# Attention mask pipeline: VectorE pos/compare/neg steps interleaved across pairs, and ScalarE compares run four pairs ahead of the evacuation

A Trainium2 kernel in raw Bass, reviewed for correctness before it was run.

## The reference

~~~python
import numpy as np
import jax
import jax.numpy as jnp
def _softmax(x, axis=-1):
    return jax.nn.softmax(x, axis=axis)
def _gelu(x):
    return jax.nn.gelu(x, approximate=True)
def _silu(x):
    return jax.nn.silu(x)
def _sigmoid(x):
    return jax.nn.sigmoid(x)
def _layernorm(x, axis=-1, eps=1e-5):
    m = jnp.mean(x, axis=axis, keepdims=True)
    v = jnp.var(x, axis=axis, keepdims=True)
    return (x - m) / jnp.sqrt(v + eps)
def _scatter_add(tgt, idx, src, axis=0):
    return tgt.at[idx].add(src)
def _segment_sum(src, seg, n):
    return jax.ops.segment_sum(src, seg, n)
kernel_name = 'mk_adj_resnorm_d1_adj_1024_4cbaf3'
def setup_inputs(seed: int = 0):
    np.random.seed(seed)
    _w = jnp.asarray
    def _rec_inputs():
        import jax
        import jax.numpy as jnp
        _gk = jax.random.key(seed)
        x = -0.0002928 + 1 * jax.random.normal(jax.random.fold_in(_gk, 1), (4096, 1024), jnp.float32)
        _w = (1.0 + jnp.arange(4096, dtype=jnp.float32)) ** -0.5
        _w = _w / _w.mean()
        _pij = jnp.clip(0.0078125 * _w[:, None] * _w[None, :], 0.0, 1.0)
        _a = jax.random.uniform(jax.random.fold_in(_gk, 2), (4096, 4096)) < _pij
        _af = _a.astype(jnp.float32)
        adj = _af
        return x, adj
    x, adj = _rec_inputs()
    def _L0_gnn_setup():
        import jax, jax.numpy as jnp
        import numpy as np
        N = 4096
        D_IN = 1024
        H = 16
        DH = D_IN // H
        ALPHA = 0.2
        MASK_VAL = -65500.0
        key = jax.random.key(seed)
        ks = jax.random.split(key, 7)
        x = jax.random.normal(ks[0], (N, D_IN), dtype=jnp.float32)
        adj = jax.random.randint(ks[1], (N, N), 0, 2).astype(jnp.float32)
        s = 1.0 / np.sqrt(D_IN)
        W_seq = jax.random.normal(ks[2], (D_IN, D_IN), dtype=jnp.float32) * s
        a1 = jax.random.normal(ks[3], (DH,), dtype=jnp.float32) / np.sqrt(DH)
        a2 = jax.random.normal(ks[4], (DH,), dtype=jnp.float32) / np.sqrt(DH)
        W_out = jax.random.normal(ks[5], (D_IN, D_IN), dtype=jnp.float32) * s
        b_out = jax.random.normal(ks[6], (D_IN,), dtype=jnp.float32) * 0.01
        return {'x': x, 'adj': adj, 'W_seq': W_seq, 'a1': a1, 'a2': a2, 'W_out': W_out, 'b_out': b_out}
    _L0_gnn_all = _L0_gnn_setup()
    _L0_gnn_in = {k: v for k, v in _L0_gnn_all.items() if k in ('W_seq', 'a1', 'a2', 'W_out', 'b_out', )}
    del _L0_gnn_all
    return {
        "x": x,
        "adj": adj,
        "L0_gnn_W_seq": _L0_gnn_in["W_seq"],
        "L0_gnn_a1": _L0_gnn_in["a1"],
        "L0_gnn_a2": _L0_gnn_in["a2"],
        "L0_gnn_W_out": _L0_gnn_in["W_out"],
        "L0_gnn_b_out": _L0_gnn_in["b_out"],
    }
def reference(x, adj, L0_gnn_W_seq, L0_gnn_a1, L0_gnn_a2, L0_gnn_W_out, L0_gnn_b_out):
    import jax
    import jax.numpy as jnp
    def _L0_gnn_ref(x, adj, W_seq, a1, a2, W_out, b_out):
        import jax, jax.numpy as jnp
        import numpy as np
        N = 4096
        D_IN = 1024
        H = 16
        DH = D_IN // H
        ALPHA = 0.2
        MASK_VAL = -65500.0
        seq = (x @ W_seq).reshape(N, H, DH)
        score1 = jnp.einsum('nhd,d->hn', seq, a1)
        score2 = jnp.einsum('nhd,d->hn', seq, a2)
        scores = score1[:, :, None] + score2[:, None, :]
        scores = jax.nn.leaky_relu(scores, negative_slope=ALPHA)
        scores = scores + (1.0 - adj)[None, :, :] * MASK_VAL
        attn = jax.nn.softmax(scores, axis=-1)
        hidden = jnp.einsum('hij,jhd->ihd', attn, seq).reshape(N, D_IN)
        hidden = hidden @ W_out + b_out
        return jax.nn.elu(hidden)
    x = _layernorm(x + _L0_gnn_ref(x, adj, L0_gnn_W_seq, L0_gnn_a1, L0_gnn_a2, L0_gnn_W_out, L0_gnn_b_out), axis=-1)
    return x
_drawn_inputs = setup_inputs
def setup_inputs(seed=0):
    import zlib
    import numpy as np
    out = dict(_drawn_inputs(seed))
    spreads = {}
    factors = {'L0_gnn_b_out': 6.155}
    for name, (base, spread) in spreads.items():
        noise = np.random.default_rng([zlib.crc32(name.encode()), seed]).standard_normal(out[name].shape)
        drawn = base * np.exp(spread * noise) if base else spread * noise
        out[name] = jnp.asarray(drawn.astype(out[name].dtype))
    for name, factor in factors.items():
        out[name] = (out[name] * factor).astype(out[name].dtype)
    return out
~~~

## The kernel before

This version passed the check below.

~~~python
import math
from contextlib import ExitStack
import concourse.bass as bass
from concourse import mybir
F32 = mybir.dt.float32
F16 = mybir.dt.float16
BF16 = mybir.dt.bfloat16
F8 = mybir.dt.float8e4
U8 = mybir.dt.uint8
I8 = mybir.dt.int8
U16 = mybir.dt.uint16
ALU = mybir.AluOpType
ACT = mybir.ActivationFunctionType
AX = mybir.AxisListType
P = 128
N, D, H = 4096, 1024, 16
DH = D // H
NT = N // P
KT = D // P
HALF = D // 2
HH = H // 2
BLK = 8
BN = BLK * P
NB = N // BN
G = H * NB
NQ = NT // 2
V1 = DH + 1
V2 = 2 * V1
CT = NT // NB
EPS = 1e-5
W_SCALE = 256.0
H_SCALE = 16.0
V_SCALE = 2.0 ** 15
MASK_ONE = 64.0
CMP_SLOTS = 4
SLOT = [q % 3 for q in range(NQ - 1)] + [1]
LAST_USE = [max(p - NQ for p in range(NQ + q) if SLOT[p % NQ] == SLOT[q]) for q in range(NQ)]
RS = 9
DMA = 16
def build(nc, x, adj, w_seq, a1, a2, w_out, b_out, out):
    seq_d = nc.dram_tensor("seq_d", (N, D), F32).ap()
    hid_d = nc.dram_tensor("hid_d", (N, D), F32).ap()
    wo_d = nc.dram_tensor("wo_d", (2, KT, P, D), F16).ap()
    s1_d = nc.dram_tensor("s1_d", (H * NT, P), F32).ap()
    x_t = x.rearrange("(t p) c -> t p c", p=P)
    adj_t = adj.rearrange("(t p) c -> t p c", p=P)
    out_t = out.rearrange("(t p) c -> t p c", p=P)
    seq_st = seq_d.rearrange("(t p) c -> t p c", p=P)
    hid_t = hid_d.rearrange("(t p) c -> t p c", p=P)
    seq_ld = seq_d.rearrange("(b t p) (h d) -> h b p t d", p=P, t=CT, d=DH)
    hid_st = hid_d.rearrange("(b t p) (h d) -> h b p t d", p=P, t=BLK, d=DH)
    s1_g = s1_d.rearrange("(g t) p -> g (t p)", t=BLK)
    ctx = ExitStack()
    with ctx:
        def sb(name, shape, dt, c=None):
            return (c or ctx).enter_context(nc.sbuf_tensor(name, shape, dt))
        def sem(name):
            return ctx.enter_context(nc.semaphore(name))
        ident_f = sb("ident_f", [P, P], F32)
        ph13 = ExitStack()
        adjT = sb("adjT", [P, NT, N], U8, ph13)
        s1 = sb("s1", [P, H, NT], F32, ph13)
        s2 = sb("s2", [P, H, NT], F32, ph13)
        stat = sb("stat", [P, 2, H], F32, ph13)
        stat_r = sb("stat_r", [P, 2, H], F32, ph13)
        ph1 = ExitStack()
        ident_b = sb("ident_b", [P, P], BF16, ph1)
        w_hi = sb("w_hi", [P, KT, D], F16, ph1)
        w_lo = sb("w_lo", [P, KT, D], F16, ph1)
        xin = sb("xin", [P, 2, D], F32, ph1)
        xT_hi = sb("xT_hi", [P, 2, D], F16, ph1)
        xT_lo = sb("xT_lo", [P, 2, D], F16, ph1)
        seq_o = sb("seq_o", [P, D], F32, ph1)
        prod = sb("prod", [P, HALF], F32, ph1)
        adj_in = sb("adj_in", [P, 2, N], BF16, ph1)
        a_row = sb("a_row", [P, 2, DH], F32, ph1)
        smax = sb("smax", [P, H, NT], F32, ph1)
        degree = sb("degree", [P, 2], F32, ph1)
        lonely = sb("lonely", [P, 1], F32, ph1)
        ph1.close()
        ph3 = ExitStack()
        ns2, rowA = s2, s1
        rowC = sb("rowC", [P, H, NT], F32, ph3)
        colB = sb("colB", [P, 2, H, NT], F32, ph3)
        rhs = sb("rhs", [P, 2, NT, 2, V2], F16, ph3)
        s1row = sb("s1row", [P, 2, BN], F32, ph3)
        cmp = sb("cmp", [P, CMP_SLOTS, 2, BN], U8, ph3)
        pos = sb("pos", [P, 3, 2, BN], U8, ph3)
        neg = sb("neg", [P, 3, 2, BN], U8, ph3)
        stage = sb("stage", [P, CT, DH], F32, ph3)
        vbuf = sb("vbuf", [P, CT, V1], F32, ph3)
        mix = sb("mix", [P, BLK, V2], F32, ph3)
        vcol = sb("vcol", [P, 2, CT], F32, ph3)
        den = sb("den", [P, 3, BLK], F32, ph3)
        amax = sb("amax", [P, H], F32, ph3)
        ginv = sb("ginv", [P, H], F32, ph3)
        ph3.close()
        tmpa = rhs[:, 0, 0:4 * H * NT // V2 // 2 + 2, :, :].rearrange("p a b c -> p (a b c)")[
            :, 0:4 * H * NT].bitcast(F32).rearrange("p (r h t) -> p r h t", r=2, t=NT)
        w_raw = adjT[:, NT - KT:NT, :].bitcast(F32)
        wo_raw = adjT[:, 0:4, 3 * N // 4:N].bitcast(F32)
        wo_part = [adjT[:, 4 + 2 * i:6 + 2 * i, 3 * N // 4:N].bitcast(F16) for i in range(2)]
        s1T = cmp[:, :, :, :].rearrange("p a b c -> p (a b c)")[:, 0:4 * 4 * P].bitcast(F32)\
            .rearrange("p (k c) -> p k c", k=4)
        ph13.close()
        ph4 = ExitStack()
        o_w = sb("o_w", [P, 2, KT, D], F16, ph4)
        o_hi, o_lo = o_w[:, 0, :, :], o_w[:, 1, :, :]
        hin = sb("hin", [P, 2, D], F32, ph4)
        xres = sb("xres", [P, 2, D], F32, ph4)
        b_row = sb("b_row", [P, D], F32, ph4)
        hT_hi = sb("hT_hi", [P, 2, D], F16, ph4)
        hT_lo = sb("hT_lo", [P, 2, D], F16, ph4)
        zbuf = sb("zbuf", [P, 2, D], F32, ph4)
        ebuf = sb("ebuf", [P, 2, D], F32, ph4)
        ybuf = sb("ybuf", [P, 2, D], F32, ph4)
        bnst = sb("bnst", [P, 2, 6], F32, ph4)
        mv = sb("mv", [P, 2], F32, ph4)
        nmr = sb("nmr", [P, 2, 2], F32, ph4)
        rstd = sb("rstd", [P, 2], F32, ph4)
        minus_half = sb("minus_half", [P, 1], F32, ph4)
        ph4.close()
        ps = ctx.enter_context(nc.psum_tensor("ps", [P, 8, HALF], F32))
        xT_ps = ps[:, 0:2, :].rearrange("p a c -> p (a c)")
        adjT_ps = [ps[:, 2 + b, :].bitcast(BF16).rearrange("p (g c) -> p g c", c=P) for b in range(2)]
        proj_ps = [ps[:, 4 + b, :] for b in range(4)]
        names = """ident_made a_loaded w_hi_made w_split
            degree_made lonely_made adj_fixed xT_written xhi_made xlo_made adjT_written adjT_act
            adjT_dve proj_written seq_copied seq_reduced prod_made score_made
            stat_made stat_reduced ginv_made expin_made exp_made s1T_written s1T_copied
            s1_stored cmp_act cmp_dve pos_made neg_made pos_used neg_used rhs_step
            bank_ready bank_free mixA_made parts_added den_made den_step hout_made hid_stored stage_loaded
            wo_read wo_step wo_stored wo_loaded b_loaded
            half_made hT_written hhi_made hlo_made o_written
            z_made e_in_made e_made y_made y2_made bn_made mv_made rstd_made nmr_made yn_made
            """.split()
        s = type("Sems", (), {n: sem(n) for n in names})
        x_loaded, adj_loaded, seq_stored, s1row_loaded, hin_loaded, \
            xres_loaded, o_stored = ([sem(f"{n}_{u}") for u in range(2)] for n in (
                "x_loaded", "adj_loaded", "seq_stored", "s1row_loaded", "hin_loaded", "xres_loaded", "o_stored"))
        w_loaded = [sem(f"w_loaded_{k}") for k in range(KT)]
        tally = {e: sem(e + "_tally") for e in ("sp", "act", "dve", "pe")}
        def wait_alone(eng, name, semaphore, value):
            eng.wait_ge(semaphore, value)
            eng.sem_inc(tally[name], 1)
        def row_loads(g, slot):
            return (g - slot) * (DMA // 2) + DMA
        block = ctx.enter_context(nc.Block())
        @block.sync
        def _(sp):
            sp.dma_start(a_row[:, 0, :], a1.partition_broadcast(P)).then_inc(s.a_loaded, DMA)
            sp.dma_start(a_row[:, 1, :], a2.partition_broadcast(P)).then_inc(s.a_loaded, DMA)
            for k in range(KT):
                sp.dma_start(w_raw[:, k, :], w_seq[k * P:(k + 1) * P, :]).then_inc(w_loaded[k], DMA)
                if k < 2:
                    sp.dma_start(xin[:, k, :], x_t[k, :, :]).then_inc(x_loaded[k], DMA)
            def load_x(r0, r1):
                with sp.Fori(r0, r1) as r:
                    for u in range(2):
                        sp.wait_ge(s.xT_written, 2 * r + u - 1)
                        sp.dma_start(xin[:, u, :], x_t[2 * r + u, :, :]).then_inc(x_loaded[u], DMA)
            load_x(1, 3 * NT // 8)
            sp.wait_ge(s.wo_stored, 2 * KT * DMA)
            load_x(3 * NT // 8, NT // 2)
            sp.wait_ge(s.s1T_copied, 1)
            sp.dma_start(s1_d.rearrange("(k r) c -> r k c", r=P), s1T).then_inc(s.s1_stored, DMA)
            for n in range(2):
                sp.wait_ge(seq_stored[n], (NT + 1) * DMA)
            def load_stage(head, part):
                sp.dma_start(stage[:, :, :], seq_ld[head, part, :, :, :]).then_inc(s.stage_loaded, DMA)
            sp.wait_ge(s.s1T_written, 1)
            load_stage(0, 0)
            sp.wait_ge(s.s1_stored, DMA)
            def load_row(g, slot):
                sp.dma_start(s1row[:, slot, :], s1_g[g, :].partition_broadcast(P)).then_inc(s1row_loaded[slot], DMA)
            load_row(0, 0)
            load_row(1, 1)
            for c in range(1, NB + 1):
                sp.wait_ge(s.rhs_step, RS * c)
                load_stage(c // NB, c % NB)
            def store_hidden(head, part, g):
                sp.wait_ge(s.hout_made, g + 1)
                sp.dma_start(hid_st[head, part, :, :, :], mix[:, :, 0:DH]).then_inc(s.hid_stored, DMA)
            def next_row(g, slot):
                wait_alone(sp, "sp", s.cmp_act, (g + 1) * (NT * 3 // 4))
                wait_alone(sp, "sp", s.cmp_dve, (g + 1) * (NT // 4))
                load_row(g + 2, slot)
            with sp.Fori(0, H - 2) as hd:
                for b in range(NB):
                    g, c = hd * NB + b, b + 5
                    store_hidden(hd, b, g)
                    next_row(g, b % 2)
                    sp.wait_ge(s.rhs_step, RS * (g + 5))
                    load_stage(hd + c // NB, c % NB)
            for g in range(G - 2 * NB, G - 1):
                store_hidden(g // NB, g % NB, g)
                if g + 2 < G:
                    next_row(g, g % 2)
                if g + 5 < G:
                    sp.wait_ge(s.rhs_step, RS * (g + 5))
                    load_stage((g + 5) // NB, (g + 5) % NB)
            sp.wait_ge(s.neg_made, NQ * G)
            sp.dma_start(o_w[:, :, :, :], wo_d.rearrange("i k p c -> p i k c")).then_inc(s.wo_loaded, DMA)
            sp.dma_start(b_row[:, :], b_out.partition_broadcast(P)).then_inc(s.b_loaded, DMA)
            def load_out(t, u):
                sp.dma_start(hin[:, u, :], hid_t[t, :, :]).then_inc(hin_loaded[u], DMA)
                sp.dma_start(xres[:, u, :], x_t[t, :, :]).then_inc(xres_loaded[u], DMA)
            load_out(0, 0)
            load_out(1, 1)
            store_hidden(H - 1, NB - 1, G - 1)
            sp.wait_ge(s.hid_stored, G * DMA)
            with sp.Fori(1, NT // 2) as r:
                for u in range(2):
                    sp.wait_ge(s.hT_written, 2 * r + u - 1)
                    sp.wait_ge(s.y_made, 2 * r + u - 1)
                    load_out(2 * r + u, u)
            for u in range(2):
                sp.wait_ge(o_stored[u], (NT // 2 + 1) * DMA)
        @block.gpsimd
        def _(pool):
            for i, m in enumerate((ident_b, ident_f)):
                nc.gpsimd.memset(m[:, :], 0.0).then_inc(s.ident_made, 1)
                pool.wait_ge(s.ident_made, 2 * i + 1)
                nc.gpsimd.affine_select(out=m[:, :], in_=m[:, :], compare_op=ALU.not_equal, fill=1.0,
                                        base=0, pattern=[[-1, P]], channel_multiplier=1)\
                    .then_inc(s.ident_made, 1)
            def load_adj(r0, r1):
                with pool.Fori(r0, r1) as r:
                    for u in range(2):
                        pool.wait_ge(s.adjT_written, 4 * (2 * r + u - 1))
                        pool.dma_start(adj_in[:, u, :], adj_t[2 * r + u, :, :]).then_inc(adj_loaded[u], DMA)
            for u in range(2):
                pool.dma_start(adj_in[:, u, :], adj_t[u, :, :]).then_inc(adj_loaded[u], DMA)
            for k in range(KT):
                pool.dma_start(wo_raw, w_out[k * P:(k + 1) * P, :].rearrange("p (a c) -> p a c", a=4))\
                    .then_inc(s.wo_read, DMA)
                load_adj(k + 1, k + 2)
                pool.wait_ge(s.wo_read, (k + 1) * DMA)
                nc.gpsimd.tensor_scalar(wo_raw, wo_raw, W_SCALE, None, ALU.mult).then_inc(s.wo_step, 1)
                pool.wait_ge(s.wo_step, 3 * k + 1)
                if k:
                    pool.wait_ge(s.wo_stored, 2 * k * DMA)
                hi, lo = (w.rearrange("p i (a c) -> p i a c", a=2) for w in wo_part)
                whole = wo_raw.rearrange("p (i a) c -> p i a c", a=2)
                nc.gpsimd.tensor_copy(hi, whole).then_inc(s.wo_step, 1)
                pool.wait_ge(s.wo_step, 3 * k + 2)
                nc.gpsimd.tensor_tensor(lo, whole, hi, ALU.subtract).then_inc(s.wo_step, 1)
                pool.wait_ge(s.wo_step, 3 * k + 3)
                for i, part in enumerate(wo_part):
                    pool.dma_start(wo_d[i, k, :, :].rearrange("p (a c) -> p a c", a=2), part)\
                        .then_inc(s.wo_stored, DMA)
            load_adj(KT + 1, NT // 2)
            pool.wait_ge(s.stat_made, 2)
            nc.gpsimd.partition_all_reduce(stat_r[:, :, :], stat[:, :, :], P, bass.bass_isa.ReduceOp.max)\
                .then_inc(s.stat_reduced, 1)
            pool.wait_ge(s.exp_made, 3)
            pool.wait_ge(s.ginv_made, 2)
            def chunk(c, head, part, par):
                pool.wait_ge(s.stage_loaded, (c + 1) * DMA)
                if not isinstance(c, int):
                    pool.wait_ge(s.bank_ready, BLK * NB * (head - 1))
                ts = bass.ds(part * CT, CT)
                nc.gpsimd.tensor_tensor(vcol[:, :, :], colB[:, :, head, ts],
                                        ginv[:, bass.ds(head, 1)].unsqueeze(2).to_broadcast([P, 2, CT]),
                                        ALU.mult).then_inc(s.rhs_step, 1)
                pool.wait_ge(s.rhs_step, RS * c + 1)
                for br in range(2):
                    n = RS * c + 1 + 4 * br
                    nc.gpsimd.tensor_tensor(vbuf[:, :, 0:DH], stage[:, :, :],
                                            vcol[:, br, :].unsqueeze(2).to_broadcast([P, CT, DH]),
                                            ALU.mult).then_inc(s.rhs_step, 1)
                    nc.gpsimd.tensor_copy(vbuf[:, :, DH], colB[:, br, head, ts]).then_inc(s.rhs_step, 1)
                    pool.wait_ge(s.rhs_step, n + 2)
                    nc.gpsimd.tensor_copy(rhs[:, par, ts, br, 0:V1], vbuf[:, :, :]).then_inc(s.rhs_step, 1)
                    pool.wait_ge(s.rhs_step, n + 3)
                    nc.gpsimd.tensor_tensor(rhs[:, par, ts, br, V1:V2], vbuf[:, :, :],
                                            rhs[:, par, ts, br, 0:V1], ALU.subtract)\
                        .then_inc(s.rhs_step, 1)
                    pool.wait_ge(s.rhs_step, n + 4)
            for c in range(NB):
                chunk(c, 0, c, 0)
            def combine(g):
                pool.wait_ge(s.bank_free, BLK * (g + 2))
                both = mix[:, :, 0:DH]
                nc.gpsimd.tensor_tensor(both, both, mix[:, :, V1:V1 + DH], ALU.add)\
                    .then_inc(s.parts_added, 1)
                pool.wait_ge(s.parts_added, g + 1)
                pool.wait_ge(s.den_made, g + 1)
                nc.gpsimd.tensor_tensor(both, both,
                                        den[:, 2, :].unsqueeze(2).to_broadcast([P, BLK, DH]), ALU.mult)\
                    .then_inc(s.hout_made, 1)
            for b in range(NB):
                chunk(b + NB, 1, b, 1)
                combine(b)
            with pool.Fori(1, H - 1) as hd:
                par = (hd + 1) % 2
                for b in range(NB):
                    chunk((hd + 1) * NB + b, hd + 1, b, par)
                    combine(hd * NB + b)
            for b in range(NB):
                combine((H - 1) * NB + b)
            pool.wait_ge(s.hid_stored, G * DMA)
            nc.gpsimd.memset(minus_half[:, :], -0.5).then_inc(s.half_made, 1)
            pool.wait_ge(s.half_made, 1)
            with pool.Fori(0, NT // 2) as r:
                for u in range(2):
                    t = 2 * r + u
                    pool.wait_ge(s.mv_made, 2 * t + 2)
                    nc.gpsimd.tensor_tensor(rstd[:, u:u + 1], mv[:, 1:2], minus_half[:, :], ALU.pow)\
                        .then_inc(s.rstd_made, 1)
        @block.scalar
        def _(act):
            for k in range(KT):
                act.wait_ge(w_loaded[k], DMA)
                nc.scalar.activation(w_hi[:, k, :], w_raw[:, k, :], ACT.Copy, scale=W_SCALE)\
                    .then_inc(s.w_hi_made, 1)
            def degrees(t, r, u):
                act.wait_ge(adj_loaded[u], (r + 1) * DMA)
                nc.scalar.activation(adj_in[:, u, :], adj_in[:, u, :], ACT.Copy,
                                     accum_out=degree[:, u:u + 1]).then_inc(s.degree_made, 1)
            def x_high(t, u):
                act.wait_ge(s.xT_written, t + 1)
                nc.scalar.activation(xT_hi[:, u, :], xT_ps, ACT.Copy).then_inc(s.xhi_made, 1)
            def adj_copy(t, g):
                act.wait_ge(s.adjT_written, 4 * t + g + 1)
                nc.scalar.activation(adjT[:, 8 * g:8 * g + 8, bass.ds(t * P, P)], adjT_ps[0],
                                     ACT.Copy).then_inc(s.adjT_act, 1)
            def seq_copy(t, u, n):
                act.wait_ge(s.proj_written, 2 * t + n + 1)
                act.wait_ge(s.seq_reduced, 2 * t + n + 1)
                act.wait_ge(seq_stored[n], (t + 1) * DMA)
                nc.scalar.activation(seq_o[:, n * HALF:(n + 1) * HALF], proj_ps[2 * u + n],
                                     ACT.Copy, scale=1.0 / W_SCALE).then_inc(s.seq_copied, 1)
                act.wait_ge(s.seq_copied, 2 * t + n + 1)
                act.dma_start(seq_st[t, :, n * HALF:(n + 1) * HALF],
                              seq_o[:, n * HALF:(n + 1) * HALF]).then_inc(seq_stored[n], DMA)
            def project_tile(t, r, u, more):
                adj_copy(t, 0)
                seq_copy(t, u, 0)
                adj_copy(t, 2)
                if more:
                    x_high(t + 1, 1 - u)
                    degrees(t + 1, r + u, 1 - u)
                seq_copy(t, u, 1)
            x_high(0, 0)
            degrees(0, 0, 0)
            with act.Fori(0, NT // 2 - 1) as r:
                for u in range(2):
                    project_tile(2 * r + u, r, u, True)
            for u in range(2):
                project_tile(NT - 2 + u, NT // 2 - 1, u, u == 0)
            act.wait_ge(s.s1T_written, 1)
            for n in range(2):
                act.wait_ge(seq_stored[n], (NT + 1) * DMA)
            nc.scalar.activation(s1T, ps[:, 0, :].rearrange("p (k c) -> p k c", k=4), ACT.Copy)\
                .then_inc(s.s1T_copied, 1)
            act.wait_ge(s.expin_made, 2)
            nc.scalar.activation(rowA[:, :, :], rowA[:, :, :], ACT.Exp).then_inc(s.exp_made, 1)
            nc.scalar.activation(rowC[:, :, :], rowC[:, :, :], ACT.Exp).then_inc(s.exp_made, 1)
            act.wait_ge(s.expin_made, 4)
            nc.scalar.activation(colB[:, :, :, :], colB[:, :, :, :], ACT.Exp).then_inc(s.exp_made, 1)
            act.wait_ge(s.s1_stored, DMA)
            def compare(slot_row, head, j, slot, jj):
                nc.scalar.activation(cmp[:, slot, jj, :].bitcast(I8), s1row[:, slot_row, :], ACT.Sign,
                                     scale=-1.0, bias=ns2[:, head, j:j + 1]).then_inc(s.cmp_act, 1)
            def pairs(g, head, slot_row, qs):
                for q in qs:
                    if q == 0:
                        act.wait_ge(s1row_loaded[slot_row], row_loads(g, slot_row))
                    if not (isinstance(g, int) and g == 0 and q < CMP_SLOTS):
                        wait_alone(act, "act", s.pos_made, NQ * g + q - CMP_SLOTS + 1)
                    compare(slot_row, head, 2 * q, q % CMP_SLOTS, 0)
                    if q % 2 == 0:
                        compare(slot_row, head, 2 * q + 1, q % CMP_SLOTS, 1)
            def evacuate(g, head, part):
                if not isinstance(g, int) or g > 0:
                    act.wait_ge(s.hid_stored, g * DMA)
                for k in range(BLK):
                    act.wait_ge(s.bank_ready, BLK * g + k + 1)
                    nc.scalar.activation(mix[:, k, :], ps[:, k, 0:V2], ACT.Copy,
                                         scale=rowA[:, head, bass.ds(part * BLK + k, 1)])\
                        .then_inc(s.mixA_made, 1)
            act.wait_ge(s.exp_made, 3)
            act.wait_ge(s.ginv_made, 1)
            pairs(0, 0, 0, (0, 1))
            pairs(0, 0, 0, range(2, NQ))
            pairs(1, 0, 1, (0, 1))
            evacuate(0, 0, 0)
            with act.Fori(0, H - 1) as hd:
                for b in range(1, NB + 1):
                    g = hd * NB + b
                    h_, b_ = hd + b // NB, b % NB
                    pairs(g, h_, b % 2, range(2, NQ))
                    pairs(g + 1, hd + (b + 1) // NB, (b + 1) % 2, (0, 1))
                    evacuate(g, h_, b_)
            for g in range(G - NB + 1, G):
                pairs(g, H - 1, g % 2, range(2, NQ))
                if g + 1 < G:
                    pairs(g + 1, H - 1, (g + 1) % 2, (0, 1))
                evacuate(g, H - 1, g % NB)
            def hidden_high(t, u):
                act.wait_ge(s.hT_written, t + 1)
                nc.scalar.activation(hT_hi[:, u, :], xT_ps, ACT.Copy, scale=H_SCALE).then_inc(s.hhi_made, 1)
            def output_tile(t, u, more):
                if more:
                    hidden_high(t + 1, 1 - u)
                act.wait_ge(s.e_in_made, t + 1)
                nc.scalar.activation(ebuf[:, u, :], ebuf[:, u, :], ACT.Exp).then_inc(s.e_made, 1)
                act.wait_ge(s.nmr_made, t + 1)
                nc.scalar.activation(ybuf[:, u, :], ybuf[:, u, :], ACT.Identity,
                                     scale=rstd[:, u:u + 1], bias=nmr[:, u, 0:1]).then_inc(s.yn_made, 1)
                act.wait_ge(s.yn_made, t + 1)
                act.dma_start(out_t[t, :, :], ybuf[:, u, :]).then_inc(o_stored[u], DMA)
            hidden_high(0, 0)
            with act.Fori(0, NT // 2 - 1) as r:
                for u in range(2):
                    output_tile(2 * r + u, u, True)
            for u in range(2):
                output_tile(NT - 2 + u, u, u == 0)
        @block.vector
        def _(dve):
            nc.vector.sem_inc(s.seq_reduced, 2)
            for n in range(2):
                nc.vector.sem_inc(seq_stored[n], DMA)
            for k in range(KT):
                dve.wait_ge(s.w_hi_made, k + 1)
                nc.vector.scalar_tensor_tensor(out=w_lo[:, k, :], in0=w_raw[:, k, :], scalar=W_SCALE,
                                               in1=w_hi[:, k, :], op0=ALU.mult, op1=ALU.subtract)\
                    .then_inc(s.w_split, 1)
            dve.wait_ge(s.a_loaded, 2 * DMA)
            def fix_adj(t, u):
                dve.wait_ge(s.degree_made, t + 1)
                nc.vector.tensor_scalar(lonely[:, :], degree[:, u:u + 1], 0.0, None, ALU.is_equal)\
                    .then_inc(s.lonely_made, 1)
                dve.wait_ge(s.lonely_made, t + 1)
                nc.vector.tensor_scalar(adj_in[:, u, :], adj_in[:, u, :], lonely[:, 0:1], MASK_ONE,
                                        ALU.max, ALU.mult).then_inc(s.adj_fixed, 1)
            def x_low(t, u):
                dve.wait_ge(s.xhi_made, t + 1)
                nc.vector.tensor_tensor(xT_lo[:, u, :], xT_ps, xT_hi[:, u, :], ALU.subtract)\
                    .then_inc(s.xlo_made, 1)
            def adj_copy(t, g):
                dve.wait_ge(s.adjT_written, 4 * t + g + 1)
                nc.vector.tensor_copy(adjT[:, 8 * g:8 * g + 8, bass.ds(t * P, P)], adjT_ps[1])\
                    .then_inc(s.adjT_dve, 1)
            def scores(t, n):
                dve.wait_ge(s.seq_copied, 2 * t + n + 1)
                half = seq_o[:, n * HALF:(n + 1) * HALF].rearrange("p (h d) -> p h d", d=DH)
                pr = prod[:, :].rearrange("p (h d) -> p h d", d=DH)
                hs = slice(n * HH, (n + 1) * HH)
                for v, dst in ((0, s1), (1, s2)):
                    i = 4 * t + 2 * n + v
                    nc.vector.tensor_tensor(pr, half, a_row[:, v, :].unsqueeze(1)
                                            .to_broadcast([P, HH, DH]), ALU.mult).then_inc(s.prod_made, 1)
                    dve.wait_ge(s.prod_made, i + 1)
                    nc.vector.tensor_reduce(dst[:, hs, bass.ds(t, 1)].rearrange("p h o -> p (h o)"),
                                            pr, AX.X, ALU.add).then_inc(s.score_made, 1)
                    dve.wait_ge(s.score_made, i + 1)
                nc.vector.tensor_reduce(smax[:, hs, bass.ds(t, 1)].rearrange("p h o -> p (h o)"),
                                        half, AX.X, ALU.max, apply_absolute_value=True)\
                    .then_inc(s.seq_reduced, 1)
            def project_tile(t, u, more):
                adj_copy(t, 1)
                scores(t, 0)
                adj_copy(t, 3)
                if more:
                    x_low(t + 1, 1 - u)
                    fix_adj(t + 1, 1 - u)
                scores(t, 1)
            x_low(0, 0)
            fix_adj(0, 0)
            with dve.Fori(0, NT // 2 - 1) as r:
                for u in range(2):
                    project_tile(2 * r + u, u, True)
            for u in range(2):
                project_tile(NT - 2 + u, u, u == 0)
            dve.wait_ge(s.seq_reduced, 2 * NT + 2)
            dve.wait_ge(s.score_made, 4 * NT)
            nc.vector.tensor_reduce(stat[:, 0, :], s2[:, :, :], AX.X, ALU.max).then_inc(s.stat_made, 1)
            nc.vector.tensor_reduce(stat[:, 1, :], smax[:, :, :], AX.X, ALU.max).then_inc(s.stat_made, 1)
            dve.wait_ge(s.stat_reduced, 1)
            dve.wait_ge(s.s1T_written, 1)
            for n in range(2):
                dve.wait_ge(seq_stored[n], (NT + 1) * DMA)
            top = stat_r[:, 0, :].unsqueeze(2).to_broadcast([P, H, NT])
            nc.vector.tensor_scalar(amax[:, :], stat_r[:, 1, :], 1e-30, None, ALU.max).then_inc(s.den_step, 1)
            nc.vector.tensor_tensor(tmpa[:, 0, :, :], s1[:, :, :], top, ALU.add).then_inc(s.den_step, 1)
            nc.vector.tensor_tensor(tmpa[:, 1, :, :], s2[:, :, :], top, ALU.subtract).then_inc(s.den_step, 1)
            dve.wait_ge(s.den_step, 3)
            nc.vector.tensor_scalar(rowA[:, :, :], tmpa[:, 0, :, :], 0.8, 0.0, ALU.mult, ALU.min)\
                .then_inc(s.expin_made, 1)
            nc.vector.tensor_scalar(rowC[:, :, :], tmpa[:, 0, :, :], -0.8, 0.0, ALU.mult, ALU.min)\
                .then_inc(s.expin_made, 1)
            nc.vector.tensor_scalar(colB[:, 0, :, :], tmpa[:, 1, :, :], math.log(V_SCALE), None, ALU.add)\
                .then_inc(s.expin_made, 1)
            nc.vector.tensor_scalar(colB[:, 1, :, :], tmpa[:, 1, :, :], 0.2, math.log(V_SCALE),
                                    ALU.mult, ALU.add).then_inc(s.expin_made, 1)
            nc.vector.tensor_scalar(ns2[:, :, :], s2[:, :, :], -1.0, None, ALU.mult).then_inc(s.ginv_made, 1)
            nc.vector.reciprocal(ginv[:, :], amax[:, :]).then_inc(s.ginv_made, 1)
            dve.wait_ge(s.exp_made, 3)
            nc.vector.sem_inc(s.bank_free, BLK)
            def masks(g, head, part, slot_row, qs):
                for q in qs:
                    cs, sl = q % CMP_SLOTS, SLOT[q]
                    start = isinstance(g, int) and g == 0
                    if q % 2 == 1:
                        if q == 1:
                            dve.wait_ge(s1row_loaded[slot_row], row_loads(g, slot_row))
                        if not (start and q < CMP_SLOTS):
                            dve.wait_ge(s.pos_made, NQ * g + q - CMP_SLOTS + 1)
                        nc.vector.tensor_scalar(cmp[:, cs, 1, :], s1row[:, slot_row, :],
                                                ns2[:, head, 2 * q + 1:2 * q + 2], MASK_ONE,
                                                ALU.is_gt, ALU.mult).then_inc(s.cmp_dve, 1)
                        dve.wait_ge(s.cmp_dve, NQ // 2 * g + q // 2 + 1)
                    dve.wait_ge(s.cmp_act, 3 * NQ // 2 * g + 3 * (q // 2) + 2 + q % 2)
                    last = LAST_USE[q]
                    if last == -1:
                        if not start:
                            dve.wait_ge(s.bank_ready, BLK * g)
                    elif not (start and last < 0):
                        dve.wait_ge(s.pos_used, (NQ - 1) * g + last + 1 + (last < 0))
                    a_ = adjT[:, 2 * q:2 * q + 2, bass.ds(part * BN, BN)].bitcast(U16)
                    nc.vector.tensor_tensor(pos[:, sl, :, :].bitcast(U16), a_, cmp[:, cs, :, :].bitcast(U16),
                                            ALU.bitwise_and).then_inc(s.pos_made, 1)
                    if last != -1 and not (start and last < 0):
                        dve.wait_ge(s.neg_used, (NQ - 1) * g + last + 1 + (last < 0))
                    dve.wait_ge(s.pos_made, NQ * g + q + 1)
                    nc.vector.tensor_tensor(neg[:, sl, :, :].bitcast(U16), a_, pos[:, sl, :, :].bitcast(U16),
                                            ALU.bitwise_xor).then_inc(s.neg_made, 1)
            def evacuate(g, head, part):
                for k in range(BLK):
                    dve.wait_ge(s.mixA_made, BLK * g + k + 1)
                    nc.vector.scalar_tensor_tensor(out=mix[:, k, :], in0=ps[:, k, V2:2 * V2],
                                                   scalar=rowC[:, head, bass.ds(part * BLK + k, 1)],
                                                   in1=mix[:, k, :], op0=ALU.mult, op1=ALU.add)\
                        .then_inc(s.bank_free, 1)
                dve.wait_ge(s.bank_free, BLK * (g + 2))
                if not (isinstance(g, int) and g == 0):
                    dve.wait_ge(s.hout_made, g)
                nc.vector.tensor_tensor(den[:, 0, :], mix[:, :, DH], mix[:, :, V1 + DH], ALU.add)\
                    .then_inc(s.den_step, 1)
                dve.wait_ge(s.den_step, 2 * g + 4)
                nc.vector.reciprocal(den[:, 1, :], den[:, 0, :]).then_inc(s.den_step, 1)
                dve.wait_ge(s.den_step, 2 * g + 5)
                nc.vector.tensor_scalar(den[:, 2, :], den[:, 1, :], amax[:, bass.ds(head, 1)], None, ALU.mult)\
                    .then_inc(s.den_made, 1)
            masks(0, 0, 0, 0, range(0, NQ))
            masks(1, 0, 1, 1, (0, 1))
            evacuate(0, 0, 0)
            with dve.Fori(0, H - 1) as hd:
                for b in range(1, NB + 1):
                    g = hd * NB + b
                    h_, b_ = hd + b // NB, b % NB
                    masks(g, h_, b_, b % 2, range(2, NQ))
                    masks(g + 1, hd + (b + 1) // NB, (b + 1) % NB, (b + 1) % 2, (0, 1))
                    evacuate(g, h_, b_)
            for g in range(G - NB + 1, G):
                masks(g, H - 1, g % NB, g % 2, range(2, NQ))
                if g + 1 < G:
                    masks(g + 1, H - 1, (g + 1) % NB, (g + 1) % 2, (0, 1))
                evacuate(g, H - 1, g % NB)
            dve.wait_ge(s.b_loaded, DMA)
            for u in range(2):
                nc.vector.sem_inc(o_stored[u], DMA)
            def hidden_low(t, u):
                dve.wait_ge(s.hhi_made, t + 1)
                nc.vector.scalar_tensor_tensor(out=hT_lo[:, u, :], in0=xT_ps, scalar=H_SCALE,
                                               in1=hT_hi[:, u, :], op0=ALU.mult, op1=ALU.subtract)\
                    .then_inc(s.hlo_made, 1)
            def output_tile(t, r, u, more):
                if more:
                    hidden_low(t + 1, 1 - u)
                for n in range(2):
                    cs = slice(n * HALF, (n + 1) * HALF)
                    dve.wait_ge(s.o_written, 2 * t + n + 1)
                    nc.vector.scalar_tensor_tensor(out=zbuf[:, u, cs], in0=proj_ps[2 * u + n],
                                                   scalar=1.0 / (W_SCALE * H_SCALE), in1=b_row[:, cs],
                                                   op0=ALU.mult, op1=ALU.add).then_inc(s.z_made, 1)
                dve.wait_ge(s.z_made, 2 * t + 2)
                nc.vector.tensor_scalar(ebuf[:, u, :], zbuf[:, u, :], 0.0, None, ALU.min)\
                    .then_inc(s.e_in_made, 1)
                dve.wait_ge(s.e_in_made, t + 1)
                dve.wait_ge(xres_loaded[u], (r + 1) * DMA)
                nc.vector.scalar_tensor_tensor(out=zbuf[:, u, :], in0=zbuf[:, u, :], scalar=0.0,
                                               in1=xres[:, u, :], op0=ALU.max, op1=ALU.add)\
                    .then_inc(s.y_made, 1)
                dve.wait_ge(s.y_made, t + 1)
                dve.wait_ge(s.e_made, t + 1)
                dve.wait_ge(o_stored[u], (r + 1) * DMA)
                nc.vector.scalar_tensor_tensor(out=ybuf[:, u, :], in0=ebuf[:, u, :], scalar=-1.0,
                                               in1=zbuf[:, u, :], op0=ALU.add, op1=ALU.add)\
                    .then_inc(s.y2_made, 1)
                dve.wait_ge(s.y2_made, t + 1)
                for n in range(2):
                    nc.vector.bn_stats(bnst[:, n, :], ybuf[:, u, n * HALF:(n + 1) * HALF])\
                        .then_inc(s.bn_made, 1)
                wait_alone(dve, "dve", s.bn_made, 2 * t + 2)
                nc.vector.bn_aggr(mv[:, :], bnst[:, :, :]).then_inc(s.mv_made, 1)
                dve.wait_ge(s.mv_made, 2 * t + 1)
                nc.vector.tensor_scalar(mv[:, 1:2], mv[:, 1:2], EPS, None, ALU.add).then_inc(s.mv_made, 1)
                dve.wait_ge(s.rstd_made, t + 1)
                nc.vector.scalar_tensor_tensor(out=nmr[:, u, 0:1], in0=mv[:, 0:1], scalar=-1.0,
                                               in1=rstd[:, u:u + 1], op0=ALU.mult, op1=ALU.mult)\
                    .then_inc(s.nmr_made, 1)
            hidden_low(0, 0)
            with dve.Fori(0, NT // 2 - 1) as r:
                for u in range(2):
                    output_tile(2 * r + u, r, u, True)
            for u in range(2):
                output_tile(NT - 2 + u, NT // 2 - 1, u, u == 0)
        @block.tensor
        def _(pe):
            pe.wait_ge(s.ident_made, 4)
            def transpose_rows(src, done):
                for k in range(KT):
                    last = nc.tensor.transpose(xT_ps[:, k * P:(k + 1) * P], src[:, k * P:(k + 1) * P],
                                               ident_f[:, :])
                last.then_inc(done, 1)
            def project(bank, lhs_hi, lhs_lo, r_hi, r_lo, n):
                cs = slice(n * HALF, (n + 1) * HALF)
                for k in range(KT):
                    hi, lo = lhs_hi[:, k * P:(k + 1) * P], lhs_lo[:, k * P:(k + 1) * P]
                    nc.tensor.matmul(proj_ps[bank], hi, r_hi[:, k, cs], start=(k == 0), stop=False)
                    nc.tensor.matmul(proj_ps[bank], hi, r_lo[:, k, cs], start=False, stop=False)
                    last = nc.tensor.matmul(proj_ps[bank], lo, r_hi[:, k, cs], start=False,
                                            stop=(k == KT - 1))
                return last
            def transpose_x(t, r, u):
                pe.wait_ge(x_loaded[u], (r + 1) * DMA)
                transpose_rows(xin[:, u, :], s.xT_written)
            def transpose_adj(t, u, g):
                for i in range(8):
                    j = 8 * g + i
                    last = nc.tensor.transpose(adjT_ps[g % 2][:, i, :],
                                               adj_in[:, u, j * P:(j + 1) * P], ident_b[:, :])
                last.then_inc(s.adjT_written, 1)
            def project_tile(t, r, u, more):
                pe.wait_ge(s.adj_fixed, t + 1)
                pe.wait_ge(s.xlo_made, t + 1)
                transpose_adj(t, u, 0)
                transpose_adj(t, u, 1)
                project(2 * u, xT_hi[:, u, :], xT_lo[:, u, :], w_hi, w_lo, 0).then_inc(s.proj_written, 1)
                pe.wait_ge(s.adjT_act, 2 * t + 1)
                transpose_adj(t, u, 2)
                pe.wait_ge(s.adjT_dve, 2 * t + 1)
                transpose_adj(t, u, 3)
                if more:
                    transpose_x(t + 1, r + u, 1 - u)
                project(2 * u + 1, xT_hi[:, u, :], xT_lo[:, u, :], w_hi, w_lo, 1).then_inc(s.proj_written, 1)
            transpose_x(0, 0, 0)
            pe.wait_ge(s.w_split, KT)
            with pe.Fori(0, NT // 2 - 1) as r:
                for u in range(2):
                    project_tile(2 * r + u, r, u, True)
            for u in range(2):
                project_tile(NT - 2 + u, NT // 2 - 1, u, u == 0)
            pe.wait_ge(s.seq_reduced, 2 * NT + 2)
            for k in range(4):
                last = nc.tensor.transpose(ps[:, 0, k * P:(k + 1) * P],
                                           s1[:, 4 * k:4 * k + 4, :].rearrange("p h t -> p (h t)"),
                                           ident_f[:, :])
            last.then_inc(s.s1T_written, 1)
            pe.wait_ge(s.s1T_copied, 1)
            pe.wait_ge(s.seq_copied, 2 * NT)
            def mm(k, m, sl, jj, par, j, br, start, stop):
                return nc.tensor.matmul(ps[:, k, br * V2:(br + 1) * V2],
                                        m[:, sl, jj, k * P:(k + 1) * P].bitcast(F8),
                                        rhs[:, par, j, br, :], start=start, stop=stop,
                                        skip_group_check=True)
            with pe.Fori(0, H // 2) as hp:
                for par in range(2):
                    with pe.Fori(0, NB) as b:
                        g = (2 * hp + par) * NB + b
                        for q in range(NQ - 1):
                            sl = SLOT[q]
                            if q % (NQ // NB) == 0:
                                wait_alone(pe, "pe", s.rhs_step,
                                           RS * (NB * (2 * hp + par) + q * NB // NQ + 1))
                            wait_alone(pe, "pe", s.pos_made, NQ * g + q + 1)
                            for jj in range(2):
                                for k in range(BLK):
                                    if q == 0 and jj == 0:
                                        wait_alone(pe, "pe", s.bank_free, BLK * g + k + 1)
                                    last = mm(k, pos, sl, jj, par, 2 * q + jj, 0, q == 0 and jj == 0, False)
                            last.then_inc(s.pos_used, 1)
                            wait_alone(pe, "pe", s.neg_made, NQ * g + q + 1)
                            for jj in range(2):
                                for k in range(BLK):
                                    last = mm(k, neg, sl, jj, par, 2 * q + jj, 1, False, False)
                            last.then_inc(s.neg_used, 1)
                        q, sl = NQ - 1, SLOT[NQ - 1]
                        wait_alone(pe, "pe", s.neg_made, NQ * g + q + 1)
                        for k in range(BLK):
                            for jj in range(2):
                                mm(k, pos, sl, jj, par, 2 * q + jj, 0, False, False)
                            for jj in range(2):
                                last = mm(k, neg, sl, jj, par, 2 * q + jj, 1, False, jj == 1)
                            last.then_inc(s.bank_ready, 1)
            def transpose_hidden(t, r, u):
                pe.wait_ge(hin_loaded[u], (r + 1) * DMA)
                transpose_rows(hin[:, u, :], s.hT_written)
            def output_tile(t, r, u, more):
                pe.wait_ge(s.hlo_made, t + 1)
                project(2 * u, hT_hi[:, u, :], hT_lo[:, u, :], o_hi, o_lo, 0).then_inc(s.o_written, 1)
                if more:
                    transpose_hidden(t + 1, r + u, 1 - u)
                project(2 * u + 1, hT_hi[:, u, :], hT_lo[:, u, :], o_hi, o_lo, 1).then_inc(s.o_written, 1)
            pe.wait_ge(s.bank_free, BLK * (G + 1))
            transpose_hidden(0, 0, 0)
            pe.wait_ge(s.wo_loaded, DMA)
            with pe.Fori(0, NT // 2 - 1) as r:
                for u in range(2):
                    output_tile(2 * r + u, r, u, True)
            for u in range(2):
                output_tile(NT - 2 + u, NT // 2 - 1, u, u == 0)
_INS = ["x", "adj", "L0_gnn_W_seq", "L0_gnn_a1", "L0_gnn_a2", "L0_gnn_W_out", "L0_gnn_b_out"]
def kernel(**inputs):
    import numpy as _np
    import concourse.bacc as _bacc
    from concourse.bass_utils import run_bass_kernel_spmd as _run
    nc = _bacc.Bacc("TRN2", target_bir_lowering=False, num_devices=1)
    arrays, args = {}, []
    for name in _INS:
        a = _np.ascontiguousarray(inputs[name])
        arrays[f"in_{name}"] = a
        args.append(nc.dram_tensor(f"in_{name}", a.shape, mybir.dt.from_np(a.dtype), kind="ExternalInput").ap())
    out = nc.dram_tensor("out", (N, D), F32, kind="ExternalOutput").ap()
    build(nc, *args, out)
    r = _run(nc, [arrays], core_ids=[0])
    return r.results[0]["out"]
~~~

## The change

The change keeps VectorE from stalling on its own results while it builds the masks. `make_pos` of one pair is followed by `compare` of the next odd pair and `make_neg` of the previous pair, so each wait on `pos_made` or `cmp_dve` falls on work issued earlier. ScalarE fills all four `cmp` slots of the next group before it evacuates the current one, so VectorE finds its compares ready when it comes back from `evacuate`. The arithmetic, semaphores and slot tables are unchanged.

~~~diff
--- before.py
+++ after.py
@@ -381,23 +381,23 @@
                                          scale=rowA[:, head, bass.ds(part * BLK + k, 1)])\
                         .then_inc(s.mixA_made, 1)
             act.wait_ge(s.exp_made, 3)
             act.wait_ge(s.ginv_made, 1)
-            pairs(0, 0, 0, (0, 1))
-            pairs(0, 0, 0, range(2, NQ))
-            pairs(1, 0, 1, (0, 1))
+            early, late = range(CMP_SLOTS), range(CMP_SLOTS, NQ)
+            pairs(0, 0, 0, range(NQ))
+            pairs(1, 0, 1, early)
             evacuate(0, 0, 0)
             with act.Fori(0, H - 1) as hd:
                 for b in range(1, NB + 1):
-                    g = hd * NB + b
-                    h_, b_ = hd + b // NB, b % NB
-                    pairs(g, h_, b % 2, range(2, NQ))
-                    pairs(g + 1, hd + (b + 1) // NB, (b + 1) % 2, (0, 1))
-                    evacuate(g, h_, b_)
+                    g, n = hd * NB + b, b + 1
+                    head, part = hd + b // NB, b % NB
+                    pairs(g, head, b % 2, late)
+                    pairs(g + 1, hd + n // NB, n % 2, early)
+                    evacuate(g, head, part)
             for g in range(G - NB + 1, G):
-                pairs(g, H - 1, g % 2, range(2, NQ))
+                pairs(g, H - 1, g % 2, late)
                 if g + 1 < G:
-                    pairs(g + 1, H - 1, (g + 1) % 2, (0, 1))
+                    pairs(g + 1, H - 1, (g + 1) % 2, early)
                 evacuate(g, H - 1, g % NB)
             def hidden_high(t, u):
                 act.wait_ge(s.hT_written, t + 1)
                 nc.scalar.activation(hT_hi[:, u, :], xT_ps, ACT.Copy, scale=H_SCALE).then_inc(s.hhi_made, 1)
@@ -498,36 +498,51 @@
             nc.vector.tensor_scalar(ns2[:, :, :], s2[:, :, :], -1.0, None, ALU.mult).then_inc(s.ginv_made, 1)
             nc.vector.reciprocal(ginv[:, :], amax[:, :]).then_inc(s.ginv_made, 1)
             dve.wait_ge(s.exp_made, 3)
             nc.vector.sem_inc(s.bank_free, BLK)
-            def masks(g, head, part, slot_row, qs):
-                for q in qs:
-                    cs, sl = q % CMP_SLOTS, SLOT[q]
-                    start = isinstance(g, int) and g == 0
-                    if q % 2 == 1:
-                        if q == 1:
-                            dve.wait_ge(s1row_loaded[slot_row], row_loads(g, slot_row))
-                        if not (start and q < CMP_SLOTS):
-                            dve.wait_ge(s.pos_made, NQ * g + q - CMP_SLOTS + 1)
-                        nc.vector.tensor_scalar(cmp[:, cs, 1, :], s1row[:, slot_row, :],
-                                                ns2[:, head, 2 * q + 1:2 * q + 2], MASK_ONE,
-                                                ALU.is_gt, ALU.mult).then_inc(s.cmp_dve, 1)
-                        dve.wait_ge(s.cmp_dve, NQ // 2 * g + q // 2 + 1)
-                    dve.wait_ge(s.cmp_act, 3 * NQ // 2 * g + 3 * (q // 2) + 2 + q % 2)
-                    last = LAST_USE[q]
-                    if last == -1:
-                        if not start:
-                            dve.wait_ge(s.bank_ready, BLK * g)
-                    elif not (start and last < 0):
-                        dve.wait_ge(s.pos_used, (NQ - 1) * g + last + 1 + (last < 0))
-                    a_ = adjT[:, 2 * q:2 * q + 2, bass.ds(part * BN, BN)].bitcast(U16)
-                    nc.vector.tensor_tensor(pos[:, sl, :, :].bitcast(U16), a_, cmp[:, cs, :, :].bitcast(U16),
-                                            ALU.bitwise_and).then_inc(s.pos_made, 1)
-                    if last != -1 and not (start and last < 0):
-                        dve.wait_ge(s.neg_used, (NQ - 1) * g + last + 1 + (last < 0))
-                    dve.wait_ge(s.pos_made, NQ * g + q + 1)
-                    nc.vector.tensor_tensor(neg[:, sl, :, :].bitcast(U16), a_, pos[:, sl, :, :].bitcast(U16),
-                                            ALU.bitwise_xor).then_inc(s.neg_made, 1)
+            def compare(pair):
+                g, head, part, row, q = pair
+                if q == 1:
+                    dve.wait_ge(s1row_loaded[row], row_loads(g, row))
+                if not (isinstance(g, int) and g == 0 and q < CMP_SLOTS):
+                    dve.wait_ge(s.pos_made, NQ * g + q - CMP_SLOTS + 1)
+                nc.vector.tensor_scalar(cmp[:, q % CMP_SLOTS, 1, :], s1row[:, row, :],
+                                        ns2[:, head, 2 * q + 1:2 * q + 2], MASK_ONE,
+                                        ALU.is_gt, ALU.mult).then_inc(s.cmp_dve, 1)
+            def adj_pair(part, q):
+                return adjT[:, 2 * q:2 * q + 2, bass.ds(part * BN, BN)].bitcast(U16)
+            def make_pos(pair):
+                g, head, part, row, q = pair
+                if q % 2 == 1:
+                    dve.wait_ge(s.cmp_dve, NQ // 2 * g + q // 2 + 1)
+                dve.wait_ge(s.cmp_act, 3 * NQ // 2 * g + 3 * (q // 2) + 2 + q % 2)
+                last = LAST_USE[q]
+                start = isinstance(g, int) and g == 0
+                if last == -1:
+                    if not start:
+                        dve.wait_ge(s.bank_ready, BLK * g)
+                elif not (start and last < 0):
+                    dve.wait_ge(s.pos_used, (NQ - 1) * g + last + 1 + (last < 0))
+                nc.vector.tensor_tensor(pos[:, SLOT[q], :, :].bitcast(U16), adj_pair(part, q),
+                                        cmp[:, q % CMP_SLOTS, :, :].bitcast(U16),
+                                        ALU.bitwise_and).then_inc(s.pos_made, 1)
+            def make_neg(pair):
+                g, head, part, row, q = pair
+                last = LAST_USE[q]
+                if last != -1 and not (isinstance(g, int) and g == 0 and last < 0):
+                    dve.wait_ge(s.neg_used, (NQ - 1) * g + last + 1 + (last < 0))
+                dve.wait_ge(s.pos_made, NQ * g + q + 1)
+                nc.vector.tensor_tensor(neg[:, SLOT[q], :, :].bitcast(U16), adj_pair(part, q),
+                                        pos[:, SLOT[q], :, :].bitcast(U16),
+                                        ALU.bitwise_xor).then_inc(s.neg_made, 1)
+            def masks(pairs):
+                for i, pair in enumerate(pairs):
+                    make_pos(pair)
+                    if i + 1 < len(pairs) and pairs[i + 1][-1] % 2 == 1:
+                        compare(pairs[i + 1])
+                    if i > 0:
+                        make_neg(pairs[i - 1])
+                make_neg(pairs[-1])
             def evacuate(g, head, part):
                 for k in range(BLK):
                     dve.wait_ge(s.mixA_made, BLK * g + k + 1)
                     nc.vector.scalar_tensor_tensor(out=mix[:, k, :], in0=ps[:, k, V2:2 * V2],
@@ -543,22 +558,20 @@
                 nc.vector.reciprocal(den[:, 1, :], den[:, 0, :]).then_inc(s.den_step, 1)
                 dve.wait_ge(s.den_step, 2 * g + 5)
                 nc.vector.tensor_scalar(den[:, 2, :], den[:, 1, :], amax[:, bass.ds(head, 1)], None, ALU.mult)\
                     .then_inc(s.den_made, 1)
-            masks(0, 0, 0, 0, range(0, NQ))
-            masks(1, 0, 1, 1, (0, 1))
+            masks([(0, 0, 0, 0, q) for q in range(NQ)] + [(1, 0, 1, 1, q) for q in (0, 1)])
             evacuate(0, 0, 0)
             with dve.Fori(0, H - 1) as hd:
                 for b in range(1, NB + 1):
-                    g = hd * NB + b
-                    h_, b_ = hd + b // NB, b % NB
-                    masks(g, h_, b_, b % 2, range(2, NQ))
-                    masks(g + 1, hd + (b + 1) // NB, (b + 1) % NB, (b + 1) % 2, (0, 1))
-                    evacuate(g, h_, b_)
+                    g, n = hd * NB + b, b + 1
+                    head, part = hd + b // NB, b % NB
+                    masks([(g, head, part, b % 2, q) for q in range(2, NQ)]
+                          + [(g + 1, hd + n // NB, n % NB, n % 2, q) for q in (0, 1)])
+                    evacuate(g, head, part)
             for g in range(G - NB + 1, G):
-                masks(g, H - 1, g % NB, g % 2, range(2, NQ))
-                if g + 1 < G:
-                    masks(g + 1, H - 1, (g + 1) % NB, (g + 1) % 2, (0, 1))
+                masks([(g, H - 1, g % NB, g % 2, q) for q in range(2, NQ)]
+                      + [(g + 1, H - 1, (g + 1) % NB, (g + 1) % 2, q) for q in (0, 1) if g + 1 < G])
                 evacuate(g, H - 1, g % NB)
             dve.wait_ge(s.b_loaded, DMA)
             for u in range(2):
                 nc.vector.sem_inc(o_stored[u], DMA)
~~~

## The check

The check is the build for the chip, then a run in the instruction-level simulator with its race detector on. The run must end, and the outputs must be finite and agree with the reference within bounds. The ways it can end:

A. it passes
B. a data race: two accesses to the same memory (SBUF, PSUM or DRAM) that nothing orders, a PSUM bank conflict among them
C. a semaphore race: a wait that different increments can meet, or an increment or clear that is not ordered with a wait and can change what the wait sees
D. deadlock or hang: instructions wait on each other for ever, whether the build finds the cycle, the simulator stops, or the run times out
E. NaN or inf turns up in an output or on the way
F. wrong values: finite, but they differ from the reference by more than the check allows
G. a read of memory that was never written or still holds another tile's data, or an access out of bounds
H. the build refuses the kernel: no space, an operand or instruction that the hardware rules do not allow, or a check of the builder such as low-precision accumulation
I. the chip stops the program with an error

## The review, before the run

**Counts.** ScalarE still makes 24 compares per group: `early` gives 6 and `late` gives 18. VectorE still makes 8, because every list given to `masks` starts on an even q, so each odd pair is compared by its predecessor. The `cmp_act`, `cmp_dve`, `pos_made` and `neg_made` formulas therefore still match. The start cases (g == 0) carry over.

**`cmp` slots.** For (g+1, q=3) ScalarE waits for `pos_made` ≥ 16(g+1), which is pos(15, g). That is exactly the previous reader of slot 3. VectorE's odd writes wait for pos(q-4). Safe.

**`s1row`.** Row g+2 is loaded only after `cmp_act` ≥ 24(g+1) and `cmp_dve` ≥ 8(g+1). ScalarE's early compares of g+1 come after all of g, so the count cannot be met too soon. Safe.

**Deadlock.** neg(15, g) now follows pos(g+1, 0) and compare(g+1, 1).
- These need row g+1, which depends on combine(g-1) and the compares of group g-1, not on `bank_ready` of g.
- pos(g+1, 1) waits for `bank_ready` ≥ 8(g+1), which needs neg(15, g). That neg is issued just before it.
- ScalarE's longer run before `evacuate(g)` needs only pos(15, g), which needs `pos_used` of 13.
- No cycle found.

**`neg` slots.** PE is the only reader, and `neg_used` covers reuse. For q=1 the earlier `bank_ready` wait covers it. Safe.

**`pos` slots: least trust.** A `pos` slot has two readers: PE's matmuls and VectorE's own `make_neg`. `make_pos` waits only for PE, through `s.pos_used`. PE increments `pos_used` for a pair before it waits for that pair's `neg_made`, so the wait says nothing about neg of the same pair.

In the old order neg(q-1) waited for pos_made(q-1). That pos was issued after neg(q-3), so its completion covered the old read of the slot. The new order moves neg one step later, and the wait no longer covers it.

The first case is group 0, q=4, slot 1, previously used by q=1. VectorE issues:
- pos(2), compare(3), neg(1), which reads slot 1
- pos(3), which waits for compare(3), issued before neg(1)
- neg(2), which waits for pos_made of 2, also issued before neg(1)
- pos(4), which writes slot 1 and waits for `cmp_act` and `pos_used` ≥ 2

`cmp_act` for q=4 proves only that pos(0) was made. `pos_used` ≥ 2 proves only that neg(0) was made. Nothing proves neg(1) finished before pos(4) writes.

The same holds for the even q from 6 to 14 in every group, and for q=4 only in group 0, since later groups have an `evacuate` in between. Odd q from 3 to 13 escape through `cmp_dve`, whose compare follows neg(q-3).

q=15 is tightest. `SLOT[15]` is 1, last used by q=13, and the order is pos(14), compare(15), neg(13), pos(15). The write directly follows the read, and compare(15) was issued before neg(13). The pair (g+1, q=1) escapes, since `bank_ready` implies neg(15).

Is program order on VectorE enough? The Trainium skill's VectorE page says the DRAIN between instructions is no data-visibility fence and that a same-engine read-after-write needs a semaphore. It does not settle write-after-read. In-order streaming would probably give the right bytes, so wrong values are unlikely.

The existing code does order such pairs explicitly. `dve.wait_ge(s.score_made, i + 1)` guards the reuse of `prod`, and `dve.wait_ge(s.e_in_made, t + 1)` guards the overwrite of `zbuf` after a read. No uncovered VectorE write-after-read was found in the earlier version. A detector that wants a completion between conflicting accesses will report this one. If it accepts same-engine order for write-after-read, the version passes.

**Other.** Shapes, dtypes, bitcasts and PSUM use are untouched. ScalarE still waits for `s1_stored` before its first compare, and VectorE's compares write only `cmp` slots 1 and 3, so the `s1T` alias in slot 0 is safe. The new local names shadow nothing in use.

Chances: A 0.33, B 0.60, C 0.02, D 0.02, E 0.005, F 0.01, G 0.005, H 0.005, I 0.005.

Forecast: B

## The result

The version failed with a data race.

~~~text
RaceCondition: Single-core race (core 0)
WRITE(pos) without proper synchronization with prior op READ(pos) which is DVE instruction #506, but this WRITE is only synchronized with DVE instructions through #505.
Prior Instruction I-2843 : DVE TensorTensor wait:S[pos_made]>=2 out=[dt.uint16@neg_set+1024:[[3072, 128], [1, 1024]]] in=[dt.uint16@adjT_set+4096:[[65536, 128], [2048, 2], [1, 512]], dt.uint16@pos_set+1024:[[3072, 128], [1, 1024]]] op=AluOpType.bitwise_xor  update:S[neg_made]++1
Current Instruction I-2852 : DVE TensorTensor wait:S[pos_used]>=2 out=[dt.uint16@pos_set+1024:[[3072, 128], [1, 1024]]] in=[dt.uint16@adjT_set+16384:[[65536, 128], [2048, 2], [1, 512]], dt.uint16@cmp_set:[[4096, 128], [1, 1024]]] op=AluOpType.bitwise_and  update:S[pos_made]++1
~~~

## The repair

A later version passed the same check. Against the failing version:

~~~diff
--- before.py
+++ after.py
@@ -517,6 +517,8 @@
                 dve.wait_ge(s.cmp_act, 3 * NQ // 2 * g + 3 * (q // 2) + 2 + q % 2)
                 last = LAST_USE[q]
                 start = isinstance(g, int) and g == 0
+                if not (start and last < 0):
+                    dve.wait_ge(s.neg_made, NQ * g + last + 1)
                 if last == -1:
                     if not start:
                         dve.wait_ge(s.bank_ready, BLK * g)
~~~

## Why

**The two instructions.** Both offsets in the message can be counted out. The tensors are viewed as uint16, so one `pos` slot is 2 * 1024 bytes, or 1024 elements, and one pair of `adjT` rows is 2 * 4096 bytes, or 4096 elements.

The prior instruction waits for `pos_made` >= 2 and reads `adjT_set+4096` and `pos_set+1024`. That is `make_neg` for group 0, q=1, reading slot 1. The current instruction waits for `pos_used` >= 2, reads `adjT_set+16384` and `cmp_set`, and writes `pos_set+1024`. That is `make_pos` for group 0, q=4, since `SLOT[4]` is 1 and `LAST_USE[4]` is 1.

**The order of issue.** The new `masks` loop gives, for group 0: pos(0), compare(1), pos(1), neg(0), pos(2), compare(3), neg(1), pos(3), neg(2), pos(4). VectorE's `make_neg` is a second reader of a `pos` slot, beside the matmuls.

**Why no wait covers neg(1) before pos(4).**
- `pos_used` >= 2 means that PE has finished the pos matmuls of q=1. The last `neg_made` PE waited for before those is that of q=0.
- `cmp_act` >= 8 rests on ScalarE's compare for q=4, which waited for pos(0).
- pos(3) waits for `cmp_dve` >= 2, which is compare(3), issued just before neg(1).
- neg(2) waits for `pos_made` >= 3, which is pos(2), also issued before neg(1).

So the proof of completion stops one instruction short of the read. The message says this: the read is #506 and the write is synchronized through #505. #505 fits compare(3), although the message does not print it.

**Why the earlier version passed.** There the order was pos(3), neg(3), pos(4). neg(3) waited for `pos_made` >= 4, which is pos(3), and pos(3) was issued after neg(1). That wait was written for a read-after-write, but it also proved the older read complete. Moving `make_neg` one step later took that proof away while the waits in `make_pos` stayed the same. The wait of pos(3) for compare(3) was a second proof, since compare(3) then followed neg(2); it was lost because compare(3) is now issued before neg(1).

**The repair.** `dve.wait_ge(s.neg_made, NQ * g + last + 1)` waits for the neg of the slot's previous user. For q=4 in group 0 it asks for `neg_made` >= 2, which is neg(1). VectorE alone increments `neg_made`, once per pair, so the value names that instruction.

For a negative `last` the count also fits. With q=1, `last` is -1, the value is 16g, and that is neg(15) of group g-1. No `(last < 0)` term is needed, because `neg_made` counts 16 per group while `pos_used` counts 15. The guard `if not (start and last < 0)` skips only first uses.

The awaited neg is always issued earlier on the same engine. In the tightest cases it is the instruction directly before: neg(13) for q=15, and neg(15) of the group before for q=1. The wait therefore cannot block itself.

This is a real completion wait between reader and overwriter, so it supplies the missing order rather than hiding the gap. The repaired version passed the check.

**What has nothing to do with it.** The ScalarE change to `early` and `late`, the `cmp` slots, `s1row` and the waits for PE are the same in the failing and the repaired version.

**Not settled.** Only the first conflict is shown. By the code, even q from 6 to 14 and q=15 have the same gap; no report for them is shown. The repair covers them too. For q=1 it repeats what `bank_ready` already proves. Its cost in time is not shown.

## On a chip

Nothing shown settles whether a chip would be harmed. The Trainium skill's VectorE page reports stale data for a same-engine read-after-write without a semaphore but no measurement of a write that follows a read. The reported pair has pos(3) and neg(2) between its two accesses; the pair at q=15 is back to back, so it would be the more exposed one.

## The review in hindsight

The review was right in both the letter and the place. The deciding step was to treat the `pos` slot as having two readers: "`make_pos` waits only for PE, through `s.pos_used`." It then asked what each wait before pos(4) proves, and found that each one stops before neg(1). The reported instructions are the pair it named: group 0, q=4 overwriting slot 1 while neg(1) reads it.

It also explained why the earlier order was covered, through the `pos_made` wait inside the old neg. This agrees with the earlier version passing and the later one failing.

What it left open was whether the detector accepts same-engine order for a write after a read, which is why it kept 0.33 on passing. Its evidence for the stricter reading was the existing wait on `score_made` before `prod` is used again, and the wait on `e_in_made` before `zbuf` is overwritten. The run confirms that reading. Its statement that wrong values were unlikely was not tested.

## What to carry to other kernels

When instructions on one engine are reordered to hide latency, list every reader of each reused buffer, the engine's own reads included, and find the wait that proves each one complete before the overwrite. A wait written for one dependence may be the only proof of another, and moving its instruction can remove that proof with every semaphore count still correct. A wait on another engine's reader says nothing about a same-engine reader of the same slot unless that engine's own earlier waits cover it, as `bank_ready` covers neg(15) here, and the race detector used here asked for a completion between a VectorE read and a later VectorE write.
